# Reordering of the TensorE stream loop and of the first-layer epilogue on ScalarE, VectorE and TensorE

A Trainium2 kernel in raw Bass, reviewed for correctness before it was run.

## The reference

~~~python
import numpy as np
import jax
import jax.numpy as jnp
def _softmax(x, axis=-1):
    return jax.nn.softmax(x, axis=axis)
def _gelu(x):
    return jax.nn.gelu(x, approximate=True)
def _silu(x):
    return jax.nn.silu(x)
def _sigmoid(x):
    return jax.nn.sigmoid(x)
def _layernorm(x, axis=-1, eps=1e-05):
    m = jnp.mean(x, axis=axis, keepdims=True)
    v = jnp.var(x, axis=axis, keepdims=True)
    return (x - m) / jnp.sqrt(v + eps)
def _scatter_add(tgt, idx, src, axis=0):
    return tgt.at[idx].add(src)
def _segment_sum(src, seg, n):
    return jax.ops.segment_sum(src, seg, n)
kernel_name = 'mk_gnn_preln_d2_gnn_r8_5fbe4b'
def setup_inputs(seed: int=0):
    np.random.seed(seed)
    _w = jnp.asarray
    def _rec_inputs():
        import jax
        import jax.numpy as jnp
        _gk = jax.random.key(seed)
        x = -8.776e-05 + 1 * jax.random.normal(jax.random.fold_in(_gk, 1), (1250, 512), jnp.float32)
        src = jax.random.randint(jax.random.fold_in(_gk, 2), (40000,), 0, 1250, jnp.int32)
        dst = jnp.minimum((1250 * jax.random.uniform(jax.random.fold_in(_gk, 3), (40000,)) ** 2.0).astype(jnp.int32), 9999)
        _o = jnp.argsort(dst, stable=True)
        src = src[_o]
        dst = dst[_o]
        edge_attr_512 = -8.513e-05 + 0.999844 * jax.random.normal(jax.random.fold_in(_gk, 12), (40000, 512), jnp.float32)
        return (x, src, dst, edge_attr_512)
    x, src, dst, edge_attr_512 = _rec_inputs()
    def _L0_gnn_setup():
        import jax, jax.numpy as jnp
        import numpy as np
        N = 1250
        E = 20000
        D = 512
        key = jax.random.key(seed)
        k1, k2, k3, k4, k5 = jax.random.split(key, 5)
        node_tokens = jax.random.normal(k1, (N, D), dtype=jnp.float32)
        relation_tokens = jax.random.normal(k2, (E, D), dtype=jnp.float32)
        edge_index = jax.random.randint(k3, (2, E), 0, N, dtype=jnp.int64)
        lim_m = float(np.sqrt(6.0 / (D + D)))
        Wm = jax.random.uniform(k4, (D, D), minval=-lim_m, maxval=lim_m, dtype=jnp.float32)
        bm = jnp.zeros((D,), dtype=jnp.float32)
        lim_u = float(np.sqrt(6.0 / (2 * D + D)))
        Wu = jax.random.uniform(k5, (D, 2 * D), minval=-lim_u, maxval=lim_u, dtype=jnp.float32)
        bu = jnp.zeros((D,), dtype=jnp.float32)
        gamma = jnp.ones((D,), dtype=jnp.float32)
        beta = jnp.zeros((D,), dtype=jnp.float32)
        return {'node_tokens': node_tokens, 'relation_tokens': relation_tokens, 'edge_index': edge_index, 'num_nodes': N, 'Wm': Wm, 'bm': bm, 'Wu': Wu, 'bu': bu, 'gamma': gamma, 'beta': beta}
    _L0_gnn_all = _L0_gnn_setup()
    _L0_gnn_in = {k: v for k, v in _L0_gnn_all.items() if k in ('Wm', 'bm', 'Wu', 'bu', 'gamma', 'beta')}
    del _L0_gnn_all
    def _L1_gnn_setup():
        import jax, jax.numpy as jnp
        import numpy as np
        N_NODES = 1250
        N_EDGES = 20000
        D_IN = 512
        D_HID = 1024
        key = jax.random.key(seed)
        ks = jax.random.split(key, 8)
        feat = jax.random.normal(ks[0], (N_NODES, D_IN), dtype=jnp.float32)
        W1 = jax.random.normal(ks[1], (D_IN, D_HID), dtype=jnp.float32) * (1.0 / np.sqrt(D_IN))
        b1 = jnp.zeros((D_HID,), dtype=jnp.float32)
        W2 = jax.random.normal(ks[2], (D_HID, D_IN), dtype=jnp.float32) * (1.0 / np.sqrt(D_HID))
        b2 = jnp.zeros((D_IN,), dtype=jnp.float32)
        eps = jnp.zeros((1,), dtype=jnp.float32)
        src = jax.random.randint(ks[3], (N_EDGES,), 0, N_NODES, dtype=jnp.int32)
        dst = jax.random.randint(ks[4], (N_EDGES,), 0, N_NODES, dtype=jnp.int32)
        return {'feat': feat, 'W1': W1, 'b1': b1, 'W2': W2, 'b2': b2, 'eps': eps, 'src': src, 'dst': dst}
    _L1_gnn_all = _L1_gnn_setup()
    _L1_gnn_in = {k: v for k, v in _L1_gnn_all.items() if k in ('W1', 'b1', 'W2', 'b2', 'eps')}
    del _L1_gnn_all
    return {'x': x, 'src': src, 'dst': dst, 'edge_attr_512': edge_attr_512, 'L0_gnn_Wm': _L0_gnn_in['Wm'], 'L0_gnn_bm': _L0_gnn_in['bm'], 'L0_gnn_Wu': _L0_gnn_in['Wu'], 'L0_gnn_bu': _L0_gnn_in['bu'], 'L0_gnn_gamma': _L0_gnn_in['gamma'], 'L0_gnn_beta': _L0_gnn_in['beta'], 'L1_gnn_W1': _L1_gnn_in['W1'], 'L1_gnn_b1': _L1_gnn_in['b1'], 'L1_gnn_W2': _L1_gnn_in['W2'], 'L1_gnn_b2': _L1_gnn_in['b2'], 'L1_gnn_eps': _L1_gnn_in['eps']}
def reference(x, src, dst, edge_attr_512, L0_gnn_Wm, L0_gnn_bm, L0_gnn_Wu, L0_gnn_bu, L0_gnn_gamma, L0_gnn_beta, L1_gnn_W1, L1_gnn_b1, L1_gnn_W2, L1_gnn_b2, L1_gnn_eps):
    import jax
    import jax.numpy as jnp
    def _L0_gnn_ref(node_tokens, relation_tokens, edge_index, num_nodes, Wm, bm, Wu, bu, gamma, beta):
        import jax, jax.numpy as jnp
        import numpy as np
        N = 1250
        E = 20000
        D = 512
        head = edge_index[0]
        tail = edge_index[1]
        msg = node_tokens[head] + relation_tokens
        msg = msg @ Wm.T + bm
        agg = jax.ops.segment_sum(msg, tail, num_segments=num_nodes)
        deg = jax.ops.segment_sum(jnp.ones((msg.shape[0],), dtype=msg.dtype), tail, num_segments=num_nodes)
        agg = agg / jnp.maximum(deg, 1.0)[:, None]
        update_in = jnp.concatenate((node_tokens, agg), axis=-1)
        update = update_in @ Wu.T + bu
        out = node_tokens + jax.nn.gelu(update, approximate=False)
        mean = jnp.mean(out, axis=-1, keepdims=True)
        var = jnp.var(out, axis=-1, keepdims=True)
        return (out - mean) / jnp.sqrt(var + 1e-05) * gamma + beta
    def _L1_gnn_ref(feat, W1, b1, W2, b2, eps, src, dst):
        import jax, jax.numpy as jnp
        import numpy as np
        N_NODES = 1250
        N_EDGES = 20000
        D_IN = 512
        D_HID = 1024
        msgs = feat[src]
        neigh = jax.ops.segment_sum(msgs, dst, num_segments=feat.shape[0])
        rst = (1.0 + eps[0]) * feat + neigh
        h = jnp.maximum(rst @ W1 + b1, 0.0)
        h = h @ W2 + b2
        return h + feat
    edge_index = jnp.stack([src, dst])
    h = jnp.maximum(_layernorm(x, axis=-1), 0.0)
    x = x + _L0_gnn_ref(h, edge_attr_512, edge_index, 1250, L0_gnn_Wm, L0_gnn_bm, L0_gnn_Wu, L0_gnn_bu, L0_gnn_gamma, L0_gnn_beta)
    h = jnp.maximum(_layernorm(x, axis=-1), 0.0)
    x = x + _L1_gnn_ref(h, L1_gnn_W1, L1_gnn_b1, L1_gnn_W2, L1_gnn_b2, L1_gnn_eps, src, dst)
    return x
_drawn_inputs = setup_inputs
def setup_inputs(seed=0):
    import zlib
    import numpy as np
    out = dict(_drawn_inputs(seed))
    spreads = {'L0_gnn_bm': (0.0, 0.1),
     'L0_gnn_bu': (0.0, 0.1),
     'L0_gnn_gamma': (1.0, 0.2),
     'L0_gnn_beta': (0.0, 0.1),
     'L1_gnn_b1': (0.0, 0.8),
     'L1_gnn_b2': (0.0, 0.8)}
    factors = {'edge_attr_512': 2.818}
    for name, (base, spread) in spreads.items():
        noise = np.random.default_rng([zlib.crc32(name.encode()), seed]).standard_normal(out[name].shape)
        drawn = base * np.exp(spread * noise) if base else spread * noise
        out[name] = jnp.asarray(drawn.astype(out[name].dtype))
    for name, factor in factors.items():
        out[name] = (out[name] * factor).astype(out[name].dtype)
    return out
~~~

## The kernel before

This version passed the check below.

Parts that the change does not touch are left out, as marked.

~~~python
from contextlib import ExitStack
import concourse.bass as bass
from concourse import mybir
F32 = mybir.dt.float32
F32R = mybir.dt.float32r
BF16 = mybir.dt.bfloat16
I32 = mybir.dt.int32
U16 = mybir.dt.uint16
ALU = mybir.AluOpType
ACT = mybir.ActivationFunctionType
AX = mybir.AxisListType
P = 128
SUB = 4
SLOTS = 4
HOTS = 3
SUM_HOTS = 3
TURNS = 2
W = 22
QUAD = 32
EPS = 1e-5
COUNT_MAX = 4096
PREP_SPANS = 4
PREP_KEYS = 11
PREP_OFFS = 15
PREP_ALL = 17
def gnn_kernel(nc, x, src, dst, edge, Wm, bm, Wu, bu, gamma, beta, W1, b1, W2, b2, eps, out):
    N, D = x.shape
    E = edge.shape[0]
    HID = W1.shape[1]
    NT = -(-N // P)
    NP = NT * P
    TAIL = N - (NT - 1) * P
    FC = D // P
    KC = HID // P
    GE = SUB * P
    NG = -(-E // GE)
    ETAIL = E - (NG - 1) * GE
    GP = NG + 1
    HB = NT
    KW = HB * W
    AW = NP + W
    SWD = NP + QUAD
    QS = [(0, 512), (512, 512), (1024, 256)]
    NQ = len(QS)
    LAST = N - QS[-1][0]
    XW = 256
    NX = NP // XW
    WU_ORDER = list(range(FC, 2 * FC)) + list(range(FC))
    assert ETAIL % 2 == 0 and ETAIL <= GE // 2 and D == GE and FC == 4 and sum(n for _, n in QS) == NP
    assert len(QS) == 3 and QS[2][1] * 2 == 512 and KW <= 256 and NT == 10
    EAGER = FC - 1
    MOMENTS = 7
    COUNTED = [min(NG, (4 * (n + 1) + 2) // 3) for n in range(NG)]
    COUNTS = [list(range(COUNTED[n - 1] if n else 0, COUNTED[n])) for n in range(NG)]
    FULL = COUNTED.index(NG)
    H0_AT = list(range(2, 2 + NT))
    T_AT = [4, 5, 6] + list(range(9, 9 + 6 * (NT - 3), 6))
    QUARTERS = [n for n in range(7, FULL) if len(COUNTS[n]) == 1 or (n % 6 == 0 and 6 < n < 48)]
    U_AT = [QUARTERS[b * FC:(b + 1) * FC] for b in range(NT)]
    HH_AT = [FULL + b for b in range(NT)]
    ASIDE = {n: ("product", EAGER + n) for n in range(FC + 1 - EAGER)}
    ASIDE |= {T_AT[b]: ("transpose", b) for b in range(NT)} | {U_AT[b][0]: ("u1", b) for b in range(NT)}
    ASIDE_ORDER = [("product", k) for k in range(EAGER)] + [ASIDE[n] for n in sorted(ASIDE)]
    ASIDE_BANK = {what: 6 + n % 2 for n, what in enumerate(ASIDE_ORDER)}
    GEN_AT = U_AT[4][FC - 1]
    SMALL_AT = 16
    assert len(ASIDE) == FC + 1 - EAGER + 2 * NT and len(QUARTERS) == FC * NT and QUARTERS[-1] < FULL and GEN_AT + 1 == U_AT[5][0]
    assert all(T_AT[b] + 2 <= U_AT[b][0] for b in range(NT)) and GEN_AT not in ASIDE
    EARLY = FULL + 1
    FOLD_AT = [EARLY] + list(range(EARLY, EARLY + HB - 2))
    CONV_AT = FULL + 1
    PIECE_AT = FULL + 2
    DEG_AT = FOLD_AT[-1] + 3
    OUT_AT = PIECE_AT + NT
    BIAS_AT = [n for n in range(DEG_AT - 2, DEG_AT + NT - 1) if n != OUT_AT]
    HAS_AT = [min(OUT_AT + 1 + b, NG - (NT - b + 1) // 2) for b in range(NT)]
    PIECES = [(q, c) for q in range(NQ) for c in range(NT)]
    IN_LOOP = NG - PIECE_AT
    assert IN_LOOP <= 2 * NT and HAS_AT[-1] < NG and DEG_AT < OUT_AT and len(FOLD_AT) == HB - 1
    assert len(BIAS_AT) == NT and all(BIAS_AT[b] <= HAS_AT[b] for b in range(NT))
    DEG_BANK = 2
    CONV_AHEAD = 4
    CHUNK_BANK = [0, 1, 4, 5]
    at = [-(-nc.sbuf_base // 64) * 64]
    def place(name, shape, dt, offset=None):
        size = mybir.dt.size(dt)
        for n in shape[1:]:
            size *= n
        if offset is None:
            offset = at[0]
            at[0] += -(-size // 32) * 32
        return nc.alloc_sbuf_tensor_at(name, shape, dt, offset=offset), offset
    X, x_at = place("X", [P, NT, D], F32)
    Hl, _ = place("Hl", [P, NT, D], F32R, x_at)
    Hh, _ = place("Hh", [P, NT, D], F32R)
    U, u_at = place("U", [P, NT, D], F32)
    A16, a16_at = place("A16", [P, HB, AW], U16)
    aggT, agg_at = place("aggT", [P, FC, SWD], F32)
    Wu1T, w1_at = place("Wu1T", [P, FC, D], F32)
    CT, _ = place("CT", [P, FC, D], F32)
    W1s, _ = place("W1s", [P, FC, HID], F32, w1_at)
    W2s, _ = place("W2s", [P, KC, D], F32, a16_at)
    WuN, _ = place("WuN", [P, FC, 2 * D], F32, agg_at)
    Wu2T, _ = place("Wu2T", [P, FC, D], F32, u_at + 10240)
    WmN, _ = place("WmN", [P, FC, D], F32, u_at)
    bmB, _ = place("bmB", [P, FC, P], F32, u_at + 8192)
    acc, _ = place("acc", [P, NP], U16, w1_at)
    Dsum, _ = place("Dsum", [P, NP], F32, w1_at + NP * 2)
    TB = 3
    xt = [place(f"xt{i}", [P, D], F32, w1_at + i * 2048)[0] for i in range(TB)]
    PAIRS = -(-NG // 2)
# ... lines 112 to 120 left out
    AR, _ = place("AR", [P, NT, NP], F32R, stream_at)
    hid, _ = place("hid", [P, KC, NP], F32, stream_at)
    assert stream_at + NT * NP * 4 <= arc_at + NT * 256 * 4
    oneS = [place("oneS0", [P, 2, 2, P, 2], BF16)[0]]
    g_names = ["dst_f", "valid", "big", "hi_f", "srel", "lo_f", "key", "tmp"]
# ... lines 126 to 131 left out
    oneS += [place(f"oneS{s}", [P, 2, 2, P, 2], BF16, sources_at + (s - 1) * P * 16)[0] for s in range(1, HOTS)]
    assert sources_at + (HOTS - 1) * P * 16 <= arc_at + NT * 512 * 4
    genE, _ = place("genE", [P, SUB, D], F32, arc_at)
    idx_at = -(-at[0] // 32) * 32
# ... lines 136 to 138 left out
    rest, _ = place("rest", [P, D], F32, idx_at)
    assert idx_at + TB * 2048 <= at[0]
    gen_at = at[0]
    h0t = [place(f"h0t{i}", [P, D], F32)[0] for i in range(TB)]
# ... lines 143 to 146 left out
    idxT["hit"], _ = place("T_hit", [P, SUB, GP], F32, gen_at + SUB * P * 8)
    assert SUB * P * 8 + SUB * GP * 4 <= TB * 2048
    iotaF, _ = place("iotaF", [P, P], F32)
    iotaP, _ = place("iotaP", [P, 256, 2], BF16)
# ... lines 151 to 185 left out
    has, _ = place("has", [P, NT], F32)
    assert at[0] <= nc.sbuf_usable_end, at[0] - nc.sbuf_usable_end
    ctx = ExitStack()
    with ctx:
        ps = ctx.enter_context(nc.psum_tensor("ps", [P, 8, 512], F32))
        def sem(name):
            return ctx.enter_context(nc.semaphore(name))
# ... lines 193 to 301 left out
        TP = ETAIL // 2
        GEN = NG * (1 + HB)
        @block.sync
        def _(sp):
# ... lines 306 to 311 left out
            for n in range(NG):
# ... lines 313 to 329 left out
                if n == SMALL_AT + 8:
                    sp.dma_start(gammaB[:], gamma.rearrange("(a d) -> a d", a=1).broadcast_to([P, D])).then_inc(late_in, 16)
                if n == GEN_AT + 2:
                    sp.wait_ge(prep, PREP_ALL)
                    uncovered = sp.value_load(nunc[0:1, 0:1], min_val=0, max_val=2 * E)
# ... lines 335 to 368 left out
        def _(pool):
# ... lines 370 to 383 left out
            def add_sums_of(n):
                _, loaded = nc.values_load_multi_w_load_instructions(
                    offrow[0:1, n * 4:n * 4 + 2].bitcast(I32), engines=(mybir.EngineType.Pool,), min_val=0, max_val=(NP << 16) - 1,
                    skip_runtime_bounds_check_because="a pair of least indices of nodes")
                for half, first in enumerate((loaded[0] & 0xFFFF, loaded[0] >> 16)):
                    first = nc.s_assert_within(first, 0, NP - 1, skip_runtime_bounds_check_because="each is the least of indices of nodes")
                    cols = aggT[:, :, bass.ds(first, W)]
                    if half == 0:
                        pool.wait_ge(turned_out, n + 1)
                    if n > 0 or half > 0:
                        pool.wait_ge(early_step, n * 2 + half)
                    sums = turned_sums[n % TURNS][:].rearrange("p (f q) -> p f q", f=FC)[:, :, half * QUAD:half * QUAD + W]
                    nc.gpsimd.tensor_tensor(cols, sums, cols, ALU.add).then_inc(early_step, 1)
            pool.wait_ge(offs_in, 16)
            pool.wait_ge(sums_zero, 1)
            for n in range(EARLY):
                add_sums_of(n)
            for k in range(NT + 2):
# ... lines 402 to 418 left out
        def _(act):
# ... lines 420 to 477 left out
            for n in range(NG):
                for b in range(NT):
                    if U_AT[b][FC - 1] == n - 1:
                        u1_out(b)
                if n < EARLY:
                    packed_copy(n)
                if 0 < n <= EARLY:
                    turned_copy(n - 1)
                if n - 1 in ASIDE:
                    kind, k = ASIDE[n - 1]
                    if kind == "product" and k < FC:
                        product_out(k)
                    elif kind == "transpose":
# ... lines 491 to 505 left out
            large = act.value_load(most1[0:1, 0:1], min_val=0, max_val=E + P)
            act.wait_ge(sum_step, 2 * (NG - EARLY))
            act.wait_ge(piece_mm, 2 * NT)
            with act.If(large > COUNT_MAX):
# ... lines 510 to 512 left out
                act.wait_ge(extra_add, NX * NT)
            def full_conv(c):
                nc.scalar.copy(AR[:, c, :], A16[:, c, 0:NP]).then_inc(conv, 1)
            def h0_again(b):
                act.wait_ge(xt_in[b % TB], 16 * (b // TB + 1))
                if b >= TB:
                    act.wait_ge(o_sum, b - TB + 1)
                nc.scalar.activation(h0t[b % TB][:], xt[b % TB][:], ACT.Relu, bias=nb0[:, b:b + 1], scale=rs0[:, b:b + 1]).then_inc(h0t_ready, 1)
            def gelu(b):
                act.wait_ge(t_ready, b + 1)
                nc.scalar.activation(tt[b % TB][:], tt[b % TB][:], ACT.Gelu).then_inc(g_ready, 1)
            def x1_squares(b):
                act.wait_ge(x1_mean, b + 1)
                act.wait_ge(piece_mm, 2 * NT + b + 1)
                nc.scalar.activation(X[:, b, :], U[:, b, :], ACT.Square, bias=mv2[:, b, 0:1], accum_out=mv2[:, b, 1:2]).then_inc(x1_square, 1)
            def h1(b):
                act.wait_ge(nb2_ready, b + 1)
                act.wait_ge(x1_square, b + 1)
                nc.scalar.activation(X[:, b, :], U[:, b, :], ACT.Relu, bias=nb[:, b:b + 1], scale=rs2[:, b:b + 1]).then_inc(h1_ready, 1)
            def h1_high(b):
                act.wait_ge(h1_ready, b + 1)
                nc.scalar.copy(Hh[:, b, :], X[:, b, :]).then_inc(hi1_ready, 1)
            def h1T(b):
                act.wait_ge(h1T_mm, b + 1)
                act.wait_ge(c_mm, b + 1)
                nc.scalar.activation(aggT[:, :, b * P:(b + 1) * P], ps[:, 6 + b % 2, :].rearrange("p (f n) -> p f n", f=FC),
                                     ACT.Copy, scale=eps1[:, 0:1]).then_inc(h1T_done, 1)
            act.wait_ge(eps_ready, 2)
            full_conv(0)
            h0_again(0)
            for c in range(1, CONV_AHEAD):
                full_conv(c)
            for k in range(NT + 4):
                if k >= 2 and k - 2 + CONV_AHEAD < NT:
                    full_conv(k - 2 + CONV_AHEAD)
                for work, lag in ((gelu, 0), (x1_squares, 2), (h1, 3), (h1_high, 3), (h1T, 3)):
                    if 0 <= k - lag < NT:
                        work(k - lag)
                    if work is gelu and k + 1 < NT:
                        h0_again(k + 1)
            act.wait_ge(rst_mm, 4)
            def hidden(start, cols, n):
                for k in range(KC):
                    act.wait_ge(hid_mm, n * KC + k + 1)
                    nc.scalar.activation(hid[:, k, bass.ds(start, cols)], ps[:, CHUNK_BANK[k % 4], 0:cols], ACT.Relu,
                                         bias=b1C[:, k:k + 1]).then_inc(hid_done, 1)
            with act.Fori(0, NQ - 1) as q:
                hidden(q * 512, 512, q)
            hidden(QS[-1][0], N - QS[-1][0], NQ - 1)
        @block.vector
        def _(dve):
            V = nc.vector
            count = [0]
            def step(ins):
                count[0] += 1
                ins.then_inc(prep, 1)
                dve.wait_ge(prep, count[0])
            V.memset(ps[:, 0:2, 0:256], 0.0).then_inc(banks_zero, 1)
            dve.wait_ge(consts, 2)
            V.tensor_scalar(ident[:], iotaF[:], pid[:, 0:1], None, ALU.is_equal).then_inc(ident_ready, 1)
            dve.wait_ge(idx_in, 64)
            G = slice(0, NG)
            def halves(t):
                return t[G, :].rearrange("g (h p) -> g h p", h=2)
            step(V.tensor_copy(dst_f[G, :], dst_i[G, :]))
            step(V.tensor_reduce(m4[G, 0:2], halves(dst_f), AX.X, ALU.min))
            step(V.tensor_tensor(halves(srel), halves(dst_f), m4[G, 0:2].rearrange("g (h a) -> g h a", a=1).broadcast_to([NG, 2, GE // 2]), ALU.subtract))
            step(V.tensor_scalar(hi_f[G, :].bitcast(I32), src_i[G, :], 7, None, ALU.logical_shift_right))
            assert count[0] == PREP_SPANS
            step(V.tensor_scalar(src_i[G, :], src_i[G, :], P - 1, None, ALU.bitwise_and))
            step(V.tensor_copy(hi_f[G, :], hi_f[G, :].bitcast(I32)))
# ... lines 584 to 588 left out
            step(V.tensor_copy(offs[G, 0:2], m4[G, 0:2]))
            assert count[0] == PREP_KEYS
            step(V.tensor_scalar(valid[G, :], dst_f[G, :], float(N), None, ALU.is_lt))
            step(V.scalar_tensor_tensor(big[G, :], srel[G, :], float(W), valid[G, :], ALU.is_ge, ALU.mult))
            step(V.tensor_reduce(m4[G, 2:3], big[G, :], AX.X, ALU.add))
            step(V.tensor_copy(offs[G, 2:3], m4[G, 2:3]))
            assert count[0] == PREP_OFFS
            def index_table(q, name):
                dve.wait_ge(idxT_mm, q + 1)
# ... lines 598 to 609 left out
            def pair_hots(p, hot, width, name, ready):
                if p >= HOTS:
                    dve.wait_ge(counts_done, 2 * (p - HOTS + 1))
                groups = min(2, NG - 2 * p)
                halves_of = 2 * groups
                iota = iotaP[:, 0:width].rearrange("p (a c) j -> p a c j", a=1).broadcast_to([P, halves_of, width, 2])
# ... lines 616 to 621 left out
            def offsets(n):
                _, loaded = nc.values_load_multi_w_load_instructions(
                    offrow[0:1, n * 4:n * 4 + 2].bitcast(I32), engines=(mybir.EngineType.DVE,), min_val=0, max_val=(NP << 16) - 1,
                    skip_runtime_bounds_check_because="a pair of least indices of nodes")
                return [nc.s_assert_within(first, 0, NP - 1, skip_runtime_bounds_check_because="each is the least of indices of nodes")
                        for first in (loaded[0] & 0xFFFF, loaded[0] >> 16)]
            def add_counts(m, half, first):
# ... lines 629 to 634 left out
            def turn_blocks(n):
                dve.wait_ge(sums_done, n + 1)
                if n < TURNS + EARLY:
                    dve.wait_ge(early_step, (n - TURNS + 1) * 2)
                else:
                    dve.wait_ge(sum_step, (n - TURNS + 1 - EARLY) * 2)
                V.transpose(turned_sums[n % TURNS][:], ps[:, n % 2, 0:D // 2]).then_inc(blocks_turned, 1)
            def add_sums_of(n, half, first):
                cols = aggT[:, :, bass.ds(first, W)]
                if half == 0:
                    dve.wait_ge(blocks_turned, n + 1 - EARLY)
                if n == EARLY and half == 0:
                    dve.wait_ge(early_step, 2 * EARLY)
                else:
                    dve.wait_ge(sum_step, (n - EARLY) * 2 + half)
                sums = turned_sums[n % TURNS][:].rearrange("p (h k w) -> p h k w", h=2, w=QUAD)[:, half, :, 0:W]
                V.tensor_tensor(cols, sums, cols, ALU.add).then_inc(sum_step, 1)
            def bias_out():
                dve.wait_ge(ct_mm, FC + 1)
# ... lines 654 to 672 left out
            def degrees():
                dve.wait_ge(deg_mm, 1)
                V.tensor_reduce(most1_f[0:1, 0:1], ps[0:1, DEG_BANK, 256:256 + P], AX.X, ALU.max).then_inc(most_ready, 1)
                dve.wait_ge(most_ready, 1)
                V.tensor_copy(most1[0:1, 0:1], most1_f[0:1, 0:1]).then_inc(most_ready, 1)
                V.tensor_scalar(degs[:], ps[:, DEG_BANK, 384:384 + NT], 1.0, None, ALU.max).then_inc(deg_step, 1)
                V.tensor_scalar(has[:], ps[:, DEG_BANK, 384:384 + NT], 1.0, None, ALU.min).then_inc(deg_step, 1)
                dve.wait_ge(deg_step, 2)
                V.reciprocal(rdeg[:], degs[:]).then_inc(deg_step, 1)
# ... lines 682 to 715 left out
            step(V.tensor_copy(nunc[0:1, 0:1], nunc_f[0:1, 0:1]))
            assert count[0] == PREP_ALL
            dve.wait_ge(counts_zero, 2)
            count_first, sum_first = offsets(0), None
            for n in range(NG):
                if n > EARLY:
                    turn_blocks(n - 1)
                    sum_first = offsets(n - 1)
                if n > 0 and n - 1 + SUM_HOTS < NG:
                    sums_hots(n - 1 + SUM_HOTS)
                for m in COUNTS[n]:
                    first = count_first
                    add_counts(m, 0, first[0])
                    ahead = m // 2 + HOTS - 1
                    if m % 2 == 0 and ahead < PAIRS:
                        key_hots(ahead)
                    elif ahead < PAIRS:
# ... lines 733 to 735 left out
                    add_counts(m, 1, first[1])
                if n == OUT_AT:
                    dve.wait_ge(piece_mm, NT)
                    dve.wait_ge(sum_step, (n - 1 - EARLY) * 2)
                    for f in range(FC):
                        piece_out(0, f)
                    dve.wait_ge(agg_done, FC)
                if n > EARLY:
                    for half in range(2):
                        add_sums_of(n - 1, half, sum_first[half])
# ... lines 746 to 751 left out
                if n - 1 in ASIDE:
                    kind, k = ASIDE[n - 1]
                    if kind == "product" and k == FC:
                        bias_out()
                for b in range(NT):
# ... lines 757 to 761 left out
                if n == FOLD_AT[-1] + 1:
                    dve.wait_ge(fold_step, HB - 1)
                    V.tensor_reduce(most[:], Dsum[:], AX.X, ALU.max).then_inc(fold_step, 1)
                if n == DEG_AT:
                    degrees()
                for b in range(NT):
                    if BIAS_AT[b] == n:
                        add_bias(b)
                for b in range(NT):
                    if HAS_AT[b] == n:
                        has_bias(b)
                if n == GEN_AT:
                    dve.wait_ge(add_step, COUNTED[n] * 2)
                    uncovered = dve.value_load(nunc[0:1, 0:1], min_val=0, max_val=2 * E)
# ... lines 776 to 822 left out
            for half in range(2):
                add_sums_of(NG - 1, half, sum_first[half])
            dve.wait_ge(sum_step, (NG - EARLY) * 2)
            dve.wait_ge(piece_mm, 2 * NT)
            for f in range(FC):
# ... lines 828 to 852 left out
            def add_sums(products, start):
                part = aggT[:, :, start:start + products.shape[-1]]
                return V.tensor_tensor(part, products, part, ALU.add)
            def update(b):
                dve.wait_ge(c_mm, b + 1)
                V.scalar_tensor_tensor(tt[b % TB][:], ps[:, 2 + b % 2, :], rdeg[:, b:b + 1], U[:, b, :], ALU.mult, ALU.add).then_inc(t_ready, 1)
            def add_h0(b):
                dve.wait_ge(g_ready, b + 1)
                dve.wait_ge(h0t_ready, b + 1)
                V.tensor_tensor(tt[b % TB][:], tt[b % TB][:], h0t[b % TB][:], ALU.add).then_inc(o_sum, 1)
            def o_moments(b):
                dve.wait_ge(o_sum, b + 1)
                V.bn_stats(stats[:, b, :], tt[b % TB][:]).then_inc(o_stats, 1)
# ... lines 866 to 868 left out
            def o_variance(b):
                dve.wait_ge(o_aggr, b + 1)
                V.tensor_scalar(ve[:, b:b + 1], mv[:, b, 1:2], EPS, None, ALU.add).then_inc(ve1_ready, 1)
            def center(b):
                dve.wait_ge(o_aggr, b + 1)
                V.scalar_tensor_tensor(tt[b % TB][:], tt[b % TB][:], mv[:, b, 0:1], gammaB[:], ALU.subtract, ALU.mult).then_inc(centered, 1)
            def add_beta(b):
                dve.wait_ge(h0t_ready, b + 1)
                V.tensor_tensor(xt[b % TB][:], xt[b % TB][:], betaB[:], ALU.add).then_inc(xb_ready, 1)
            def add_x(b):
                dve.wait_ge(centered, b + 1)
                dve.wait_ge(rs1_ready, b + 1)
                dve.wait_ge(xb_ready, b + 1)
                V.scalar_tensor_tensor(U[:, b, :], tt[b % TB][:], rs[:, b:b + 1], xt[b % TB][:], ALU.mult, ALU.add,
                                       accum_out=x1_sum[:, b:b + 1]).then_inc(x1_ready, 1)
            def x1_moments(b):
                dve.wait_ge(x1_ready, b + 1)
                V.tensor_scalar(mv2[:, b, 0:1], x1_sum[:, b:b + 1], -1.0 / D, None, ALU.mult).then_inc(x1_mean, 1)
            def x1_variance(b):
                dve.wait_ge(x1_square, b + 1)
                V.tensor_scalar(ve2[:, b:b + 1], mv2[:, b, 1:2], 1.0 / D, EPS, ALU.mult, ALU.add).then_inc(ve2_ready, 1)
            def shift(b):
                dve.wait_ge(rs2_ready, b + 1)
                V.tensor_tensor(nb[:, b:b + 1], mv2[:, b, 0:1], rs2[:, b:b + 1], ALU.mult).then_inc(nb2_ready, 1)
            def low_h1(b):
                dve.wait_ge(hi1_ready, b + 1)
                dve.wait_ge(h1T_mm, b + 1)
                V.tensor_tensor(Hl[:, b, :], X[:, b, :], Hh[:, b, :].bitcast(F32), ALU.subtract).then_inc(split1, 1)
            dve.wait_ge(late_in, 48)
            dve.wait_ge(deg_step, 3 + NT)
            STEPS = [(x1_variance, 3), (update, 0), (center, 2), (add_h0, 1), (add_x, 2), (o_moments, 1), (x1_moments, 2), (shift, 3), (add_beta, 1),
                     (o_moments2, 1), (o_variance, 1), (low_h1, 4)]
            for k in range(NT + 5):
                if k == 5:
                    dve.wait_ge(piece_mm, 3 * NT)
                    add_sums(packed(0)[:, :, 0:LAST], QS[2][0]).then_inc(agg_done, 1)
                for work, lag in STEPS:
                    if 0 <= k - lag < NT:
                        work(k - lag)
            dve.wait_ge(h1T_done, NT)
            for n, (products, start) in enumerate(((None, 0), (packed(2), QS[1][0]), (packed(6), QS[1][0] + 256), (packed(2)[:, :, 0:LAST], QS[2][0]))):
                dve.wait_ge(rst_mm, n + 1)
                if n == 0:
                    for f in (0, 2):
                        part = aggT[:, f:f + 2, 0:512]
                        last = V.tensor_tensor(part, ps[:, CHUNK_BANK[f]:CHUNK_BANK[f] + 2, :], part, ALU.add)
                    last.then_inc(rst_done, 1)
                    continue
                add_sums(products, start).then_inc(rst_done, 1)
            dve.wait_ge(rst_done, 4)
            with dve.If(large > COUNT_MAX):
                extra(1)
            V.nop().then_inc(past_large, 1)
            for b in range(NT):
                dve.wait_ge(y_mm, b + 1)
                dve.wait_ge(res_step, 3 * b + 3)
                rows = P if b < NT - 1 else TAIL
                V.tensor_tensor(U[0:rows, b, :], ps[0:rows, 6 + b % 2, :], U[0:rows, b, :], ALU.add).then_inc(y_done, 1)
        @block.tensor
        def _(pe):
            T = nc.tensor
# ... lines 930 to 967 left out
            pe.wait_ge(banks_zero, 1)
            def sums(n):
                s, h = n % SLOTS, n % SUM_HOTS
                pe.wait_ge(hotD_ready, n + 1)
                pe.wait_ge(ea_in[s], 16 * (n // SLOTS + 1))
                if 2 <= n < EARLY + 2:
                    pe.wait_ge(packed_out, n - 1)
                elif n >= 2:
                    pe.wait_ge(blocks_turned, n - 1 - EARLY)
                if n < EARLY:
                    for j in range(2):
                        for g in range(2):
# ... lines 980 to 994 left out
            def counts(m):
# ... lines 996 to 1003 left out
                last.then_inc(counts_done, 1)
            def turn(n):
                pe.wait_ge(packed_out, n + 1)
                if n >= 2:
# ... lines 1008 to 1027 left out
            def bank_free(what):
                kind, k = what
                if kind == "product" and k < FC:
                    pe.wait_ge(ct_done, k + 1)
                elif kind == "product":
# ... lines 1033 to 1049 left out
                    return ps[:, CHUNK_BANK[f], 0:cols]
                first = {"B": 2, "C": 6, "E": 2, "D": 0}[chunk]
                return ps[:, first + f // 2, (f % 2) * 256:(f % 2) * 256 + cols]
            NODES = {"A": QS[0], "D": (QS[2][0], LAST), "E": (QS[2][0], LAST), "B": (QS[1][0], 256), "C": (QS[1][0] + 256, 256)}
            def piece(i):
                q, c = PIECES[i]
                if c == 0 and q == 0:
                    for what in ASIDE_ORDER[-2:]:
                        bank_free(what)
                if q == 0:
                    pe.wait_ge(low0_ready, c + 1)
                if c == 0 and q == 2:
                    pe.wait_ge(sum_step, 2 * (NG - EARLY))
                pe.wait_ge(piece_ready, i + 1)
                start, cols = NODES["D"] if q == 2 else QS[q]
                for f in range(FC):
                    rows = slice(f * P, (f + 1) * P)
                    if c == 0 and q == 0 and f < 2:
                        pe.wait_ge(add_step, 2 * NG)
                    if c == 0 and q == 1:
                        pe.wait_ge(agg_done, f + 1)
                    to = bank("D", f, cols) if q == 2 else ps[:, 4 + f, 0:cols]
                    here = (ARd if q == 2 else ARc)[:, c, 0:cols]
                    T.matmul(to, Hh[:, c, rows], here, start=c == 0 and (q < 2 or f % 2 == 0), stop=False)
                    last = T.matmul(to, Hl[:, c, rows], here, start=False, stop=c == NT - 1 and (q < 2 or f % 2 == 1))
                last.then_inc(piece_mm, 1)
            for n in range(NG):
                sums(n)
                if 0 < n <= EARLY:
                    turn(n - 1)
                if n == DEG_AT - 1:
                    degree_products()
                for m in COUNTS[n]:
                    counts(m)
                for b in range(NT):
                    for f in range(1, FC):
                        if U_AT[b][f] == n:
                            u1(b, f)
                if n in ASIDE:
                    aside(*ASIDE[n])
                if n == GEN_AT:
                    pe.wait_ge(prep, PREP_ALL)
                    uncovered = pe.value_load(nunc[0:1, 0:1], min_val=0, max_val=2 * E)
                    with pe.If(uncovered > 0):
                        for what in ASIDE_ORDER[:ASIDE_ORDER.index(ASIDE[max(k for k in ASIDE if k < GEN_AT)]) + 1][-2:]:
                            bank_free(what)
                        pe.wait_ge(gen_prep, 3)
                        for q, mine in enumerate((hi_f, big)):
                            transpose_indices(mine, 6 + q, gen_turned)
                        pe.wait_ge(gen_out, 3)
                        T.sem_inc(gen_mm, 1)
                        with pe.Fori(0, NT) as b:
                            with pe.Fori(0, NG) as g:
                                pe.wait_ge(gen_ea_in, 16 * (b * NG + g) + 16)
                                pe.wait_ge(gen_hot, b * GEN + g + 1)
                                for f in range(FC):
                                    for j in range(SUB):
                                        last = T.matmul(ps[:, 7, f * P:(f + 1) * P], genE[:, j, f * P:(f + 1) * P], genD[:, j, :], start=j == 0, stop=j == SUB - 1)
                                last.then_inc(gen_mm, 1)
                            with pe.Fori(0, HB * NG) as g:
                                pe.wait_ge(gen_hot, b * GEN + NG + g + 1)
                                for j in range(SUB):
                                    last = T.matmul(ps[:, 7, 0:P], genS[:, j, :], genK[:, j, :], start=j == 0, stop=j == SUB - 1)
                                last.then_inc(gen_mm, 1)
                        pe.wait_ge(gen_add, NT * GEN)
                if n >= PIECE_AT:
                    piece(n - PIECE_AT)
            for i in range(IN_LOOP, 2 * NT):
                piece(i)
            def extra(layer):
                done = layer * NX * NT
                with pe.Fori(0, NX) as q:
                    with pe.Fori(0, NT) as c:
                        pe.wait_ge(extra_ready, q * NT + c + (done + 1))
                        for f in range(FC):
                            to, rows = ps[:, CHUNK_BANK[f], 0:XW], slice(f * P, (f + 1) * P)
                            T.matmul(to, parts[:, 0, rows], rest[:, 0:XW], start=True, stop=False)
                            last = T.matmul(to, parts[:, 1, rows], rest[:, 0:XW], start=False, stop=True)
                        last.then_inc(extra_mm, 1)
                        pe.wait_ge(extra_add, q * NT + c + (done + 1))
            pe.wait_ge(most_ready, 2)
            large = pe.value_load(most1[0:1, 0:1], min_val=0, max_val=E + P)
            with pe.If(large > COUNT_MAX):
                pe.wait_ge(sum_step, 2 * (NG - EARLY))
                pe.wait_ge(agg_done, 2 * FC)
                extra(0)
            def times_A(b, chunk):
                pe.wait_ge(split1, b + 1)
                pe.wait_ge(conv, b + 1)
                start, cols = NODES[chunk]
                for f in range(FC):
                    to, rows = bank(chunk, f, cols), slice(f * P, (f + 1) * P)
                    T.matmul(to, Hh[:, b, rows], AR[:, b, start:start + cols], start=b == 0 and (cols == 512 or f % 2 == 0), stop=False)
                    last = T.matmul(to, Hl[:, b, rows], AR[:, b, start:start + cols], start=False, stop=b == NT - 1 and (cols == 512 or f % 2 == 1))
                return last
            def transpose_h1(b):
                pe.wait_ge(h1_ready, b + 1)
                if b >= 2:
                    pe.wait_ge(h1T_done, b - 1)
                for f in range(FC):
                    last = T.transpose(ps[:, 6 + b % 2, f * P:(f + 1) * P], X[:, b, f * P:(f + 1) * P], ident[:])
                last.then_inc(h1T_mm, 1)
            def map_agg(b):
                if b == 0:
                    pe.wait_ge(agg_done, FC)
                    pe.wait_ge(deg_step, 2)
                    pe.wait_ge(sum_step, 2 * (NG - EARLY))
                if b == 4:
                    pe.wait_ge(agg_done, 2 * FC)
                if b == 8:
                    pe.wait_ge(agg_done, 2 * FC + 1)
                if b >= 2:
                    pe.wait_ge(t_ready, b - 1)
                for f in range(FC):
                    last = T.matmul(ps[:, 2 + b % 2, :], aggT[:, f, b * P:(b + 1) * P], CT[:, f, :], start=f == 0, stop=f == FC - 1)
                last.then_inc(c_mm, 1)
            late_pieces = list(range(2 * NT, 3 * NT))
            def late(count):
                for _ in range(count):
                    piece(late_pieces.pop(0))
            for b in range(5):
                map_agg(b)
                late((0, 5, 0, 5, 0)[b])
            for b in range(5, NT):
                map_agg(b)
                transpose_h1(b - 5)
                if b == 6:
                    pe.wait_ge(agg_done, 2 * FC + 1)
                if b > 5:
                    times_A(b - 6, "A")
            pe.wait_ge(t_ready, NT)
            filler = [("B", b) for b in range(NT)]
            for b in range(5, NT):
                transpose_h1(b)
                times_A(b - 1, "A")
                for _ in range(1 if b < 7 else 2):
                    times_A(filler.pop(0)[1], "B")
            times_A(NT - 1, "A").then_inc(rst_mm, 1)
            for _, b in filler:
                last = times_A(b, "B")
            last.then_inc(rst_mm, 1)
            pe.wait_ge(h1T_done, NT)
            for b in range(NT):
                last = times_A(b, "C")
            last.then_inc(rst_mm, 1)
            pe.wait_ge(rst_done, 2)
            for b in range(NT):
                last = times_A(b, "E")
            last.then_inc(rst_mm, 1)
# ... lines 1199 to 1224 left out
_INS = ['x', 'src', 'dst', 'edge_attr_512', 'L0_gnn_Wm', 'L0_gnn_bm', 'L0_gnn_Wu', 'L0_gnn_bu', 'L0_gnn_gamma',
        'L0_gnn_beta', 'L1_gnn_W1', 'L1_gnn_b1', 'L1_gnn_W2', 'L1_gnn_b2', 'L1_gnn_eps']
_OUTS = [((1250, 512), 'float32')]
def kernel(**inputs):
# ... lines 1229 to 1234 left out
    for name in _INS:
        a = _np.ascontiguousarray(inputs[name])
        arrays[f"in_{name}_dram"] = a
        args.append(nc.dram_tensor(f"in_{name}_dram", a.shape, _mybir.dt.from_np(a.dtype), kind="ExternalInput").ap())
    for i, (shape, dtype) in enumerate(_OUTS):
        dt = _mybir.dt.from_np(_np.dtype(dtype))
        args.append(nc.dram_tensor(f"out_{i}_dram", shape, dt, kind="ExternalOutput").ap())
# ... lines 1242 to 1245 left out
~~~

## The change

The change aims to cut stalls around the end of the edge stream and in the first layer's epilogue. TensorE takes the last stream groups two at a time, so that two runs of `sums` come before two pieces of the adjacency product. ScalarE recomputes two h0 tiles up front and converts the remaining adjacency blocks two per step behind the critical work. VectorE puts `update` and `center` ahead of `x1_variance`, and the last ten pieces are spread differently between the `map_agg` calls.

~~~diff
--- before.py
+++ after.py
@@ -77,8 +77,11 @@
     PIECES = [(q, c) for q in range(NQ) for c in range(NT)]
     IN_LOOP = NG - PIECE_AT
     assert IN_LOOP <= 2 * NT and HAS_AT[-1] < NG and DEG_AT < OUT_AT and len(FOLD_AT) == HB - 1
     assert len(BIAS_AT) == NT and all(BIAS_AT[b] <= HAS_AT[b] for b in range(NT))
+    PAIRS_FROM = PIECE_AT + 4
+    PAIRED = [[n] for n in range(PAIRS_FROM)] + [[n for n in (k, k + 1) if n < NG] for k in range(PAIRS_FROM, NG, 2)]
+    assert PAIRS_FROM > max(EARLY, GEN_AT) and [OUT_AT, OUT_AT + 1] in PAIRED
     DEG_BANK = 2
     CONV_AHEAD = 4
     CHUNK_BANK = [0, 1, 4, 5]
     at = [-(-nc.sbuf_base // 64) * 64]
@@ -539,18 +542,19 @@
                                      ACT.Copy, scale=eps1[:, 0:1]).then_inc(h1T_done, 1)
             act.wait_ge(eps_ready, 2)
             full_conv(0)
             h0_again(0)
+            h0_again(1)
             for c in range(1, CONV_AHEAD):
                 full_conv(c)
             for k in range(NT + 4):
-                if k >= 2 and k - 2 + CONV_AHEAD < NT:
-                    full_conv(k - 2 + CONV_AHEAD)
-                for work, lag in ((gelu, 0), (x1_squares, 2), (h1, 3), (h1_high, 3), (h1T, 3)):
+                for work, lag in ((gelu, 0), (h0_again, 0), (x1_squares, 2), (h1, 3), (h1_high, 3), (h1T, 3)):
+                    if work is h0_again and k < 2:
+                        continue
                     if 0 <= k - lag < NT:
                         work(k - lag)
-                    if work is gelu and k + 1 < NT:
-                        h0_again(k + 1)
+                for c in range(CONV_AHEAD + 2 * k, min(CONV_AHEAD + 2 * k + 2, NT)):
+                    full_conv(c)
             act.wait_ge(rst_mm, 4)
             def hidden(start, cols, n):
                 for k in range(KC):
                     act.wait_ge(hid_mm, n * KC + k + 1)
@@ -895,9 +899,9 @@
                 dve.wait_ge(h1T_mm, b + 1)
                 V.tensor_tensor(Hl[:, b, :], X[:, b, :], Hh[:, b, :].bitcast(F32), ALU.subtract).then_inc(split1, 1)
             dve.wait_ge(late_in, 48)
             dve.wait_ge(deg_step, 3 + NT)
-            STEPS = [(x1_variance, 3), (update, 0), (center, 2), (add_h0, 1), (add_x, 2), (o_moments, 1), (x1_moments, 2), (shift, 3), (add_beta, 1),
+            STEPS = [(update, 0), (center, 2), (x1_variance, 3), (add_h0, 1), (add_x, 2), (o_moments, 1), (x1_moments, 2), (shift, 3), (add_beta, 1),
                      (o_moments2, 1), (o_variance, 1), (low_h1, 4)]
             for k in range(NT + 5):
                 if k == 5:
                     dve.wait_ge(piece_mm, 3 * NT)
@@ -1072,14 +1076,17 @@
                     here = (ARd if q == 2 else ARc)[:, c, 0:cols]
                     T.matmul(to, Hh[:, c, rows], here, start=c == 0 and (q < 2 or f % 2 == 0), stop=False)
                     last = T.matmul(to, Hl[:, c, rows], here, start=False, stop=c == NT - 1 and (q < 2 or f % 2 == 1))
                 last.then_inc(piece_mm, 1)
-            for n in range(NG):
-                sums(n)
-                if 0 < n <= EARLY:
-                    turn(n - 1)
-                if n == DEG_AT - 1:
+            for pair in PAIRED:
+                for n in pair:
+                    sums(n)
+                for n in pair:
+                    if 0 < n <= EARLY:
+                        turn(n - 1)
+                if DEG_AT - 1 in pair:
                     degree_products()
+                n = pair[0]
                 for m in COUNTS[n]:
                     counts(m)
                 for b in range(NT):
                     for f in range(1, FC):
@@ -1111,10 +1118,11 @@
                                 for j in range(SUB):
                                     last = T.matmul(ps[:, 7, 0:P], genS[:, j, :], genK[:, j, :], start=j == 0, stop=j == SUB - 1)
                                 last.then_inc(gen_mm, 1)
                         pe.wait_ge(gen_add, NT * GEN)
-                if n >= PIECE_AT:
-                    piece(n - PIECE_AT)
+                for n in pair:
+                    if n >= PIECE_AT:
+                        piece(n - PIECE_AT)
             for i in range(IN_LOOP, 2 * NT):
                 piece(i)
             def extra(layer):
                 done = layer * NX * NT
@@ -1168,9 +1176,9 @@
                 for _ in range(count):
                     piece(late_pieces.pop(0))
             for b in range(5):
                 map_agg(b)
-                late((0, 5, 0, 5, 0)[b])
+                late((0, 0, 3, 0, 4)[b])
             for b in range(5, NT):
                 map_agg(b)
                 transpose_h1(b - 5)
                 if b == 6:
~~~

## The check

The check is the build for the chip, then a run in the instruction-level simulator with its race detector on. The run must end, and the outputs must be finite and agree with the reference within bounds. The ways it can end:

A. it passes
B. a data race: two accesses to the same memory (SBUF, PSUM or DRAM) that nothing orders, a PSUM bank conflict among them
C. a semaphore race: a wait that different increments can meet, or an increment or clear that is not ordered with a wait and can change what the wait sees
D. deadlock or hang: instructions wait on each other for ever, whether the build finds the cycle, the simulator stops, or the run times out
E. NaN or inf turns up in an output or on the way
F. wrong values: finite, but they differ from the reference by more than the check allows
G. a read of memory that was never written or still holds another tile's data, or an access out of bounds
H. the build refuses the kernel: no space, an operand or instruction that the hardware rules do not allow, or a check of the builder such as low-precision accumulation
I. the chip stops the program with an error

## The review, before the run

**Late pieces (least trusted).** `late_pieces = list(range(2 * NT, 3 * NT))` holds ten pieces, and `late(count)` pops `count` of them.
- The old schedule `(0, 5, 0, 5, 0)` pops 10. The new one, `late((0, 0, 3, 0, 4)[b])`, pops 7.
- The following `for b in range(5, NT)` loop calls `map_agg`, `transpose_h1` and `times_A`, and never `late`. The omitted tail cannot pop more, because in the old version the list was already empty there.
- Pieces 27, 28 and 29 are therefore never issued.

**Count of `piece_mm`.** With E = 40000 and GE = 512, NG = 79, FULL = 58, EARLY = 59 and PIECE_AT = 60.
- The stream loop issues pieces 0..18 and `range(IN_LOOP, 2 * NT)` issues piece 19. The late calls add 7, so the total is 27.
- VectorE at `k == 5` executes `dve.wait_ge(piece_mm, 3 * NT)`, which needs 30.
- ScalarE's `act.wait_ge(piece_mm, 2 * NT + b + 1)` also needs 28..30 for b = 7..9.

**Where each engine stops.**
- VectorE finishes steps 0..4, so `t_ready` is 5, and then blocks at k = 5. The add that raises `agg_done` from 8 to 9 sits behind that wait.
- TensorE passes `map_agg(5)` (`t_ready` 4), `transpose_h1(0)`, `map_agg(6)` (`t_ready` 5) and `transpose_h1(1)`. It then blocks at `b == 6` on `pe.wait_ge(agg_done, 2 * FC + 1)`.
- ScalarE blocks in `gelu(5)` on `t_ready` 6.
- Nothing left can raise `piece_mm`. If the wait did not exist, the last node columns would lack source blocks 7..9.

**Early part of the new late schedule.** `x1_squares(0)` needs `piece_mm` 21, which comes after `map_agg(2)`, and that needs only `t_ready` 1. `x1_squares(2)` needs 23 and three pieces are available. `map_agg(4)` needs `t_ready` 3. Nothing stalls before VectorE's wait for 30.

**Paired stream loop.** PAIRS_FROM = 64, giving pairs [64,65] … [76,77] and [78].
- `n = pair[0]` skips the odd member's `COUNTS`, `U_AT`, `ASIDE` and `GEN_AT`. COUNTS is empty after 58 and the others lie below FULL, so nothing is lost.
- `sums(n+1)` needs `blocks_turned` n − 59, from `turn_blocks(n-1)` at VectorE trip n, which waits for `sums(n-1)`, not for `sums(n)`. That wait also protects bank `(n+1) % 2`.
- `hotD_ready` for n+1 is raised at VectorE trip n−1.
- `degree_products` runs in pair [68,69], and VectorE's `degrees()` at trip 69 waits for it. `sums(69)` needs only `turn_blocks(67)` of trip 68.
- VectorE at OUT_AT = 70 needs ten pieces, and pair [68,69] issues pieces 8 and 9. Piece 10 waits for `agg_done` as before.

**ScalarE h0 tiles.** `h0_again(0)` and `h0_again(1)` run before the loop, and the loop handles 2..9, so each runs once. From b = 3 the slot wait `o_sum >= b - 2` is met by `add_h0(b-3)` at VectorE step b−2. `add_beta(b)` still waits on `h0t_ready` before changing `xt`. The earlier write of `h0t[1]` follows the same waits as that of `h0t[0]`.

**Conversions.** 1..3 run before the loop, then 4,5 / 6,7 / 8,9 at k = 0, 1, 2. All ten run once in order, so `conv` still counts blocks. They follow `piece_mm >= 20`, as before.

**VectorE order.** `x1_variance(k-3)` needs `x1_squares(k-3)` from ScalarE step k−1, which needs `x1_moments` of VectorE step k−1. This adds no cycle.

**Numerics and build.** No dtype, shape, bank or access pattern changes. `X` shares memory with `Hl`, and `x1_squares` still waits for the piece that reads block b. A race in the omitted lines is the main remaining alternative.

Chances: A 2%, B 2%, C 1%, D 92%, E 0.5%, F 1%, G 0.5%, H 0.5%, I 0.5%.

Forecast: D.

## The result

The version deadlocked.

~~~text
DeadlockException: Deadlock detected!
simulate(): machine quiescent with 22 timeline(s) still parked — deadlock:
  core 0 I-1635: parked on SemWait { wait: SyncWait { sync_type: semaphore, id: 188, ant_name: Some("ve2_ready"), wait_mode: sem_ge_imm, wait_value: Some(3), wait_reg: None }, receive_overhead_ns: 35 }
  core 0 I-1637: parked on DeviceAcquire { device: Engine { engine: Pool, component: WAIT_STAGE }, role: OTHER, parts: DeviceParts { mask: 65535, mode: 0 } }
  core 0 I-1639: parked on DeviceAcquire { device: Engine { engine: Pool, component: WAIT_STAGE }, role: OTHER, parts: DeviceParts { mask: 65535, mode: 0 } }
  core 0 I-1641: parked on DeviceAcquire { device: Engine { engine: Pool, component: WAIT_STAGE }, role: OTHER, parts: DeviceParts { mask: 65535, mode: 0 } }
  core 0 I-1643: parked on DeviceAcquire { device: Engine { engine: Pool, component: WAIT_STAGE }, role: OTHER, parts: DeviceParts { mask: 65535, mode: 0 } }
  core 0 I-1645: parked on DeviceAcquire { device: Engine { engine: Pool, component: WAIT_STAGE }, role: OTHER, parts: DeviceParts { mask: 65535, mode: 0 } }
  core 0 I-1647: parked on DeviceAcquire { device: Engine { engine: Pool, component: WAIT_STAGE }, role: OTHER, parts: DeviceParts { mask: 65535, mode: 0 } }
  core 0 I-1649: parked on DeviceAcquire { device: Engine { engine: Pool, component: WAIT_STAGE }, role: OTHER, parts: DeviceParts { mask: 65535, mode: 0 } }
  core 0 I-1651: parked on DeviceAcquire { device: Engine { engine: Pool, component: WAIT_STAGE }, role: OTHER, parts: DeviceParts { mask: 65535, mode: 0 } }
  core 0 I-1659: parked on DeviceAcquire { device: Engine { engine: Pool, component: ISSUE_QUEUE }, role: OTHER, parts: DeviceParts { mask: 65535, mode: 0 } }
  core 0 I-2288: parked on SemWait { wait: SyncWait { sync_type: semaphore, id: 180, ant_name: Some("t_ready"), wait_mode: sem_ge_imm, wait_value: Some(6), wait_reg: None }, receive_overhead_ns: 8 }
  core 0 I-2290: parked on DeviceAcquire { device: Engine { engine: Activation, component: WAIT_STAGE }, role: OTHER, parts: DeviceParts { mask: 65535, mode: 0 } }
  core 0 I-391: parked on SemWait { wait: SyncWait { sync_type: semaphore, id: 199, ant_name: Some("x1_ready"), wait_mode: sem_ge_imm, wait_value: Some(4), wait_reg: None }, receive_overhead_ns: 0 }
  core 0 I-5425: parked on SemWait { wait: SyncWait { sync_type: semaphore, id: 165, ant_name: Some("piece_mm"), wait_mode: sem_ge_imm, wait_value: Some(30), wait_reg: None }, receive_overhead_ns: 7 }
  core 0 I-5427: parked o
~~~

## The repair

A later version passed the same check. Against the failing version:

~~~diff
--- before.py
+++ after.py
@@ -1174,18 +1174,21 @@
             late_pieces = list(range(2 * NT, 3 * NT))
             def late(count):
                 for _ in range(count):
                     piece(late_pieces.pop(0))
             for b in range(5):
                 map_agg(b)
                 late((0, 0, 3, 0, 4)[b])
             for b in range(5, NT):
                 map_agg(b)
+                if b == 5:
+                    late(3)
+                    assert not late_pieces
                 transpose_h1(b - 5)
                 if b == 6:
                     pe.wait_ge(agg_done, 2 * FC + 1)
                 if b > 5:
                     times_A(b - 6, "A")
             pe.wait_ge(t_ready, NT)
             filler = [("B", b) for b in range(NT)]
             for b in range(5, NT):
                 transpose_h1(b)
~~~

## Why

**The fault.** The new line `late((0, 0, 3, 0, 4)[b])` issues 7 pieces, where the old `(0, 5, 0, 5, 0)` issued 10. The list it pops from, `late_pieces = list(range(2 * NT, 3 * NT))`, holds 10 pieces with NT = 10. No other shown line pops it, so pieces 27, 28 and 29 are never issued.

**The count.**
- NG is 79 and PIECE_AT is 60, so the stream loop issues pieces 0..18.
- `for i in range(IN_LOOP, 2 * NT)` adds piece 19, and the late calls add pieces 20..26.
- Each piece raises `piece_mm` once, so it ends at 27.

**Waiters and holders, in code order.**
- On VectorE, at `if k == 5:`, `dve.wait_ge(piece_mm, 3 * NT)` comes before `add_sums(packed(0)[:, :, 0:LAST], QS[2][0]).then_inc(agg_done, 1)` and before every later `update`. This wait needs 30.
- On TensorE, the last `late` call that pops anything is at b = 4 of the first `map_agg` loop. After it, at b = 6 of the second loop, comes `pe.wait_ge(agg_done, 2 * FC + 1)`, which needs 9.
- VectorE therefore waits for pieces that appear nowhere in TensorE's program. TensorE then waits for the VectorE add that stands behind that wait. The root is a missing increment; TensorE's stop at `agg_done` is only its consequence.

**The tool's message agrees with this.** If VectorE has done steps 0..4 only, the values follow from the lags in `STEPS`.
- I-5425 is parked on `piece_mm` ≥ 30, which is the wait at step 5.
- `update` (lag 0) has run 5 times, so `t_ready` is 5. I-2288, followed by an entry on the Activation wait stage, is parked on 6, as `gelu(5)` would be.
- `add_x` (lag 2) has run 3 times, so `x1_ready` is 3. I-391 wants 4.
- `x1_variance` (lag 3) has run twice, so `ve2_ready` is 2. I-1635, with Pool instructions queued after it, wants 3.

For ScalarE to reach `gelu(5)`, `h1T(1)` must have passed `h1T_mm` ≥ 2. TensorE had therefore issued `transpose_h1(1)`, whose next line in the b = 6 trip is the `agg_done` wait. The printed message is cut off before any entry that can be told to be TensorE's, so that last stop is derived from the code.

**The repair.** `late(3)` at b == 5 issues pieces 27..29 and brings `piece_mm` to 30. Its position works: `map_agg(5)` needs only `t_ready` 4, which VectorE's step 3 supplies, and the call comes before TensorE's `agg_done` wait. VectorE's wait is then met, `agg_done` reaches 9, and TensorE passes b == 6.

This is a cure and does not merely silence the check. The three pieces are the products for q = 2, c = 7..9, the last of which carries the `stop` of those accumulations. On a chip, lowering VectorE's wait to 27 alone would have left ScalarE's `x1_squares(7)` waiting for 28; lowering those waits too would have dropped three source blocks from the last node columns (not run).

`assert not late_pieces` removes no fault. It makes the builder reject a schedule that leaves pieces over.

**Not involved.** The repair leaves the paired stream loop, the two early `h0_again` calls, the moved `full_conv` calls and the `STEPS` order as they were, and that version passed. None of them causes this deadlock. The split `(0, 0, 3, 0, 4)` stays too; its fault was that nothing issued the other three pieces.

**Not settled.** The entries beyond the cut are unknown.

## On a chip

The chip would hang as well: `piece_mm` can reach only 27, so VectorE's wait for 30 is never met, and the execute would end in a timeout. This rests on the code and on "Debugging Trainium Hangs" in the Trainium skill, which names unsatisfiable semaphore waits as a usual cause of kernel hangs.

## The review in hindsight

The review was right. The deciding step was adding up the literal tuple: "The old schedule `(0, 5, 0, 5, 0)` pops 10. The new one, `late((0, 0, 3, 0, 4)[b])`, pops 7."

It then checked that the second `map_agg` loop has no `late` call, and ruled out the omitted tail on the ground that the list was already empty there in the old version. Last, it carried the count to 27 against VectorE's wait for 30.

Its predicted stops match the message: VectorE at `piece_mm` 30 and ScalarE at `t_ready` 6. The `ve2_ready` and `x1_ready` entries fit its statement that VectorE finishes steps 0..4. Its stop for TensorE falls outside the printed part of the message, but it fits the ScalarE entry.

It also judged the other parts of the change safe, and the passing repair leaves those parts unchanged.

## What to carry to other kernels

When a change redistributes a fixed list of work over a schedule of literal counts, add the counts up and compare them with the length of the list. Then follow the semaphore that each item raises to its largest wait; here 27 increments met a wait for 30. An assert that the list is empty, placed in the issuing engine's program before that engine's first wait that depends on those items, finds the shortfall at build time.
